# A change to a kernel

A Trainium2 kernel in raw Bass. Each change is traced through the code before it is run; then its result is given, and at the end why.

## The inputs

The reference program's inputs, by name, type and shape:

~~~text
x: float32 [32, 512, 640]
ctx_2048: float32 [32, 77, 1024]
L0_xattn_to_q_w: float32 [640, 640]
L0_xattn_to_k_w: float32 [1024, 640]
L0_xattn_to_v_w: float32 [1024, 640]
L0_xattn_to_k_object_w: float32 [1024, 640]
L0_xattn_to_v_object_w: float32 [1024, 640]
L0_xattn_to_k_others_w: float32 [1024, 640]
L0_xattn_to_v_others_w: float32 [1024, 640]
L0_xattn_to_k_ip_w: float32 [1024, 640]
L0_xattn_to_v_ip_w: float32 [1024, 640]
L0_xattn_to_out_w: float32 [640, 640]
L0_xattn_to_out_b: float32 [640]
~~~

## The kernel

This version passes the check below. Parts that the changes do not touch are left out, as marked.

~~~python
import concourse.bass as bass
from concourse import mybir
from contextlib import ExitStack
F32, F32R = mybir.dt.float32, mybir.dt.float32r
ALU = mybir.AluOpType
ACT = mybir.ActivationFunctionType
AX = mybir.AxisListType
B, S, C = 32, 512, 640
N_TXT, CA = 77, 1024
HD = 32
P = 128
CC = C // P
KC = CA // P
QT = S // P
HG = P // HD
GK = HG * N_TXT
SQ = 32
KB = -(-N_TXT // SQ)
REST = N_TXT - (KB - 1) * SQ
ROW = (HG - 1) * N_TXT + KB * SQ + 1
K_ROW = 80
CQ = C // (P // SQ)
CK = CA // (P // SQ)
SCALE = HD ** -0.5
TOK = B * N_TXT
HALF = C // 2
DMA = 16
TB = 256
BLOCKS = -(-TOK // TB)
LAST = TOK - (BLOCKS - 1) * TB
WSLOTS = 8
BANKS = 8
OUTS = 3
CTILES = TB // P
def orders(*steps):
    return [[(word[0], int(word[1:] or 0)) for word in step.split()] for step in steps]
TENSOR = orders("S V Q2 O-8 Q3 O-7",
                "S V O-8 Q2 O-7 Q3",
                "S V Q2 O-8 Q3 O-7",
                "S V Q2 O-8 Q3 O-7",
                "S V Q2 O-8 Q3 O-7")
SCALAR = orders("K U V S0 S1 S2 S3 S4 S5 S6 S7",
                "K U V S0 S1 S2 S3 S4 X5 X6 X7 X8 X9 S5 S6 S7 D2",
                "K U V S0 S1 S2 S3 S4 S5 S6 S7",
                "K U V S0 S1 S2 S3 S4 S5 S6 S7 X10 X11 X12 X13",
                "K X14 U V S0 S1 S2 S3 S4 S5 S6 S7 D3")
VECTOR = orders("P-9 M H W Z-9 R0 R1 T0 R2 T1 Q2 R3 T2 R4 T3 P-8 R5 T4 Z-8 R6 T5 Y5 Q3 R7 T6 Y6 T7 Y7",
                "P-7 M H W Z-7 R0 Y8 R1 T0 P-6 R2 T1 Z-6 R3 T2 Y9 R4 T3 Q2 T4 L5 L6 L7 L8 L9 P-5 R5 R6 T5 R7 Q3 T6 T7",
                "M H W Z-5 R0 R1 T0 R2 T1 Q2 R3 T2 R4 T3 P-4 R5 T4 Z-4 R6 T5 Y10 Q3 R7 T6 Y11 T7",
                "P-3 M H W Z-3 R0 R1 T0 Y12 R2 T1 Q2 R3 T2 R4 T3 P-2 R5 T4 Z-2 R6 T5 Y13 Q3 R7 T6 L10 T7 L11 L12",
                "P-1 Z-1 Y14 L13 M L14 W H R0 R1 T0 R2 T1 Q2 R3 T2 R4 T3 P0 R5 T4 R6 T5 Q3 R7 T6 T7 Z0")
POOL = orders("W N0 N1 N2 N3 N4 N5 N6 N7", "W N0 N1 N2 N3 N4 N5 N6 N7", "W N0 N1 N2 N3 N4 N5 N6 N7",
              "W N0 N1 N2 N3 N4 N5 N6 N7", "W N0 N1 N2 N3 N4 N5 N6 N7")
TENSOR_FIRST = orders("S Q2 Q3 F1 F2", "S Q2 F3 F4 Q3", "S V Q2 Q3 F5", "S V Q2 Q3")
SCALAR_FIRST = orders("S0 S1 S2 S3 S4 S5 S6 F1 S7 F2",
                      "S0 S1 S2 S3 S4 F3 X5 X6 X7 X8 X9 F4 S5 S6 S7 D2",
                      "K U V S0 S1 S2 S3 S4 S5 S6 S7 F5",
                      "K U V S0 S1 S2 S3 S4 S5 S6 S7 X10 X11 X12 X13")
VECTOR_FIRST = orders("M H R0 R1 T0 R2 T1 Q2 R3 T2 Q3 R4 T3 R5 T4 R6 T5 Y5 R7 T6 Y6 T7 Y7",
                      "M H R0 Y8 R1 T0 R2 T1 Q2 R3 T2 Y9 R4 T3 T4 L5 L6 L7 L8 L9 R5 R6 T5 R7 Q3 T6 T7",
                      "M H W R0 R1 T0 R2 T1 Q2 R3 T2 R4 T3 Q3 R5 T4 R6 T5 R7 T6 T7 Y10 Y11",
                      "M H W R0 R1 T0 Y12 R2 T1 Q2 R3 T2 R4 T3 Q3 R5 T4 R6 T5 Y13 R7 T6 L10 T7 L11 L12")
POOL_FIRST = orders("N0 N1 N2 N3 N4 N5 N6 F1 N7 F2", "N0 N1 N2 N3 N4 F3 F4 N5 N6 N7", "W N0 N1 N2 N3 N4 N5 N6 N7 F5",
                    "W N0 N1 N2 N3 N4 N5 N6 N7")
SYNC = orders("A C1 B", "A G-2 B", "A B", "A C2 B", "A G-1 B")
TENSOR_END = orders("O152 V156 V157 O153 E158 O154 E159 O155 O156 O157 O158 O159")[0]
VECTOR_LAST = orders("P-1 Z-1 M H W R0 R1 T0 P0 R2 T1 R3 T2 R4 T3 P1 R5 T4 R6 T5 P2 R7 T6 T7")[0]
VECTOR_END = orders("W157 Z150 Z151 Z152 P153 Z153 W158 P154 W159 Z154 P155 P156 Z155 P157 Z156 P158 Z157 P159 Z158 Z159")[0]
ROUNDS = B // 2
PHASES = CC * ROUNDS
XT = 3
def tokens_of(j):
    return LAST if j == BLOCKS - 1 else TB
def cross_attention(nc, x, ctx, wq, wk, wv, wo, bias, out):
    k_scratch = nc.dram_tensor("k_scratch", (C, TOK), F32, kind="Internal").ap()
    v_scratch = nc.dram_tensor("v_scratch", (TOK, C), F32, kind="Internal").ap()
    p_scratch = nc.dram_tensor("p_scratch", (4, KB, P, HG * P), F32, kind="Internal").ap()
    with ExitStack() as stack:
        def sbuf(name, shape, dtype=F32):
            return stack.enter_context(nc.sbuf_tensor(name, shape, dtype))
        kept = {
            "x_raw": sbuf("x_raw", [P, 2, S // SQ, CQ]),
            "wq": sbuf("wq_split", [P, 2, CC, C], F32R),
            "wo": sbuf("wo_split", [P, 2, CC, C], F32R),
            "kv_out": sbuf("kv_out", [P, OUTS, HALF]),
        }
        x_loaded = stack.enter_context(nc.semaphore("x_loaded"))
        x_v = x.rearrange("b (n q) (i c) -> b i q n c", q=SQ, i=P // SQ)
        out_v = out.rearrange("b (n q) (i c) -> b i q n c", q=SQ, i=P // SQ)
        project = project_context(nc, stack, ctx, wq, wk, wv, wo, kept, k_scratch, v_scratch, x_v, x_loaded)
        attend(nc, project, x_v, bias, out_v, kept, k_scratch, v_scratch, p_scratch, x_loaded)
def project_context(nc, stack, ctx, wq, wk, wv, wo, kept, k_scratch, v_scratch, x_v, x_loaded):
    def sem(name):
        return stack.enter_context(nc.semaphore(name))
    with ExitStack() as memory:
        def sbuf(name, shape, dtype=F32):
            return memory.enter_context(nc.sbuf_tensor(name, shape, dtype))
        I = P // SQ
        wq_s, wo_s = kept["wq"], kept["wo"]
        stage = kept["x_raw"][:, :, :, :].rearrange("p a n c -> p (a n c)").rearrange("p (w c) -> p w c", c=C)
        wk_s = sbuf("wk_split", [P, 2, KC, C], F32R)
        wv_s = sbuf("wv_split", [P, 2, KC, C], F32R)
        ctx_raw = sbuf("ctx_raw", [P, 2, TB // SQ, CK])
        ctx_turned = sbuf("ctx_turned", [P, 2, 2, TB])
        ctx_t = [sbuf(f"ctx_t{i}", [P, 2, KC, TB], F32R) for i in range(2)]
        kv_out = kept["kv_out"]
        bank = [memory.enter_context(nc.psum_tensor(f"p1_bank{i}", [P, 512], F32)) for i in range(BANKS)]
    LOADS = ([(wk, k, 2) for k in range(0, KC, 2)] + [(wv, k, 2) for k in range(0, KC, 2)]
             + [(wq, 0, 2), (wq, 2, 2), (wq, 4, 1)] + [(wo, 0, 2), (wo, 2, 2), (wo, 4, 1)])
    CHUNKS = [(load, dram, k0 + k) for load, (dram, k0, count) in enumerate(LOADS) for k in range(count)]
    WK, WV, WQ, WO = (range(a, b) for a, b in
                      ((0, KC), (KC, 2 * KC), (2 * KC, 2 * KC + CC), (2 * KC + CC, 2 * KC + 2 * CC)))
    SPLIT_INTO = [wk_s] * KC + [wv_s] * KC + [wq_s] * CC + [wo_s] * CC
    def staged(n):
        chunk = stage[:, n % WSLOTS, :]
        return chunk.rearrange("p (i k s) -> p k i s", i=I, s=SQ) if n in WO else chunk
    def split_part(n, part):
        chunk = SPLIT_INTO[n][:, part, CHUNKS[n][2], :]
        return chunk.rearrange("p (k i s) -> p k i s", i=I, s=SQ) if n in WO else chunk
    w_loaded = [sem(f"w_loaded{i}") for i in range(len(LOADS))]
    w_high, w_split = sem("w_high"), sem("w_split")
    first_loaded = [[sem(f"first_loaded{j}{i}") for i in range(2)] for j in range(2)]
    c_loaded = [sem(f"c_loaded{i}") for i in range(2)]
    t_turned, t_high, t_split = sem("t_turned"), sem("t_high"), sem("t_split")
    unit_done, unit_copied = sem("unit_done"), sem("unit_copied")
    unit_stored = [sem(f"unit_stored{i}") for i in range(OUTS)]
    ctx_v = ctx.rearrange("(n q) (i c) -> i q n c", q=SQ, i=I)
    TU = KC // 2
    VU = CTILES * 2
    def v_units(j):
        return [(t0, min(P, tokens_of(j) - t0), hf) for t0 in range(0, tokens_of(j), P) for hf in range(2)]
    def context_of(j):
        if j < BLOCKS - 1:
            return ctx_t[j % 2]
        flat = ctx_t[j % 2][:, :, :, :].rearrange("p a k t -> p (a k t)")[:, 0:2 * KC * LAST]
        return flat.rearrange("p (a k t) -> p a k t", a=2, k=KC)
    LATE_UNITS = [(BLOCKS - 2, u) for u in (2, 3)] + [(BLOCKS - 1, u) for u in range(VU)]
    LATE = (CC + VU) * BLOCKS - len(LATE_UNITS)
    def first_unit(kind, j):
        if j == BLOCKS - 1 and kind == "K":
            return LATE - CC
        if j < 2:
            return CC * j if kind == "K" else 2 * CC + VU * j
        return (CC + VU) * j + (CC if kind == "V" else 0)
    FIRST = [(j, m) for j in range(2) for m in range(CC - 1)] + [(0, CC - 1), (1, CC - 1)]
    def key_unit(j, m):
        return FIRST.index((j, m)) if j < 2 else first_unit("K", j) + m
    def turn_no(j, u):
        return 2 * u + j if j < 2 else TU * j + u
    def value_number(j, u):
        return LATE + LATE_UNITS.index((j, u)) if (j, u) in LATE_UNITS else first_unit("V", j) + u
    def early_units(j):
        return [u for u in range(VU) if (j, u) not in LATE_UNITS]
    def bank_of(n):
        return bank[n % BANKS]
    def wait_stored(eng, n):
        for i in range(OUTS):
            eng.wait_ge(unit_stored[i], DMA * len(range(i, n, OUTS)))
    def sync(sp):
        def load_block(j):
            if j >= 2:
                sp.wait_ge(t_turned, turn_no(j - 2, TU - 1) + 1)
            n0, n1 = j * TB // SQ, (j * TB + tokens_of(j)) // SQ
            for i in range(I):
                sp.dma_start(ctx_raw[i * SQ:(i + 1) * SQ, j % 2, 0:n1 - n0, :], ctx_v[i][:, n0:n1, :])\
                  .then_inc(c_loaded[j % 2], DMA)
        def load_weights(which):
            for load in which:
                dram, k0, count = LOADS[load]
                n = CHUNKS.index((load, dram, k0))
                if n + count > WSLOTS:
                    sp.wait_ge(w_split, n + count - WSLOTS)
                w0 = n % WSLOTS
                if dram is wo:
                    for w in range(count):
                        sp.dma_start(stage[:, (n + w) % WSLOTS, :], wo[(k0 + w) * P:(k0 + w + 1) * P, :])\
                          .then_inc(w_loaded[load], DMA)
                else:
                    rows = dram.rearrange("(i k s) c -> i s k c", i=I, s=SQ)
                    for i in range(I):
                        sp.dma_start(stage[i * SQ:(i + 1) * SQ, w0:w0 + count, :], rows[i][:, k0:k0 + count, :])\
                          .then_inc(w_loaded[load], DMA)
        def load_first_halves(half):
            c0 = half * CK // 2
            for j in range(2):
                n0 = j * TB // SQ
                for i in range(I):
                    sp.dma_start(ctx_raw[i * SQ:(i + 1) * SQ, j, :, c0:c0 + CK // 2],
                                 ctx_v[i][:, n0:n0 + TB // SQ, c0:c0 + CK // 2]).then_inc(first_loaded[j][half], DMA)
        load_first_halves(0)
        load_weights(range(0, 2))
        load_first_halves(1)
        load_weights(range(2, 4))
        load_weights(range(4, 8))
        load_block(2)
        load_weights(range(8, 11))
        load_block(3)
        load_weights(range(11, 14))
        load_block(4)
        sp.wait_ge(w_split, len(CHUNKS))
        for i in range(I):
            sp.dma_start(kept["x_raw"][i * SQ:(i + 1) * SQ, 0, :, :], x_v[0][i]).then_inc(x_loaded, DMA)
        for j in range(5, BLOCKS):
            load_block(j)
    def gpsimd(pool):
        def store_key(j, m):
            n, tokens = key_unit(j, m), tokens_of(j)
            pool.wait_ge(unit_copied, n + 1)
            pool.dma_start(k_scratch[m * P:(m + 1) * P, bass.ds(j * TB, tokens)],
                           kv_out[:, n % OUTS, 0:tokens]).then_inc(unit_stored[n % OUTS], DMA)
        def store_value(j, u):
            t0, rows, hf = v_units(j)[u]
            n = value_number(j, u)
            pool.wait_ge(unit_copied, n + 1)
            pool.dma_start(v_scratch[bass.ds(j * TB + t0, rows), hf * HALF:(hf + 1) * HALF],
                           kv_out[0:rows, n % OUTS, :]).then_inc(unit_stored[n % OUTS], DMA)
        def store_values(j):
            for u in early_units(j):
                store_value(j, u)
        for j, m in FIRST:
            store_key(j, m)
        store_values(0)
        store_values(1)
        for j in range(2, BLOCKS):
            for m in range(CC):
                store_key(j, m)
            if j < BLOCKS - 1:
                store_values(j)
        return lambda i: store_value(*LATE_UNITS[i])
    def scalar(act):
        def split_weights(which):
            for n in which:
                load, dram, _ = CHUNKS[n]
                act.wait_ge(w_loaded[load], DMA * (LOADS[load][2] if dram is wo else I))
                nc.scalar.activation(split_part(n, 0), staged(n),
                                     ACT.Copy).then_inc(w_high, 1)
        def context_high(j, u):
            tokens = tokens_of(j)
            if j >= 2:
                act.wait_ge(unit_done, first_unit("V", j - 2) + VU)
            act.wait_ge(t_turned, turn_no(j, u) + 1)
            nc.scalar.activation(context_of(j)[:, 0, 2 * u:2 * u + 2, 0:tokens],
                                 ctx_turned[:, turn_no(j, u) % 2, :, 0:tokens], ACT.Copy).then_inc(t_high, 1)
        def keys_out(j, m):
            n, tokens = key_unit(j, m), tokens_of(j)
            act.wait_ge(unit_done, n + 1)
            if n >= OUTS:
                act.wait_ge(unit_stored[n % OUTS], DMA * (n // OUTS))
            nc.scalar.activation(kv_out[:, n % OUTS, 0:tokens], bank_of(n)[:, 0:tokens],
                                 ACT.Copy, scale=SCALE).then_inc(unit_copied, 1)
        def value_out(j, u, late_bank=None):
            n, rows = value_number(j, u), v_units(j)[u][1]
            source = bank_of(n) if n < LATE else late_bank
            act.wait_ge(unit_done, n + 1)
            act.wait_ge(unit_stored[n % OUTS], DMA * (n // OUTS))
            nc.scalar.activation(kv_out[0:rows, n % OUTS, :], source[0:rows, 0:HALF],
                                 ACT.Copy).then_inc(unit_copied, 1)
        def values_out(j):
            for u in early_units(j):
                value_out(j, u)
        for u in range(TU):
            for j in range(2):
                context_high(j, u)
            split_weights(WK[2 * u:2 * u + 2])
        split_weights(WV[0:6])
        for j, m in FIRST[0:2]:
            keys_out(j, m)
        split_weights(WV[6:8])
        for j, m in FIRST[2:]:
            keys_out(j, m)
        values_out(0)
        for u in range(TU):
            context_high(2, u)
        values_out(1)
        for j in range(2, BLOCKS):
            for m in range(CC):
                keys_out(j, m)
                if m < TU and j < BLOCKS - 1:
                    context_high(j + 1, m)
                if j == 2:
                    split_weights(WQ[m:m + 1])
                if j == 3:
                    split_weights(WO[m:m + 1])
            if j < BLOCKS - 1:
                values_out(j)
        return lambda i, late_bank: value_out(*LATE_UNITS[i], late_bank)
    def vector(dve):
        def split_weights(which):
            for n in which:
                dve.wait_ge(w_high, n + 1)
                nc.vector.tensor_tensor(split_part(n, 1), staged(n), split_part(n, 0).bitcast(F32),
                                        ALU.subtract).then_inc(w_split, 1)
        def turn_context(j, u):
            n = tokens_of(j) // SQ
            if j < 2 and u % (TU // 2) == 0:
                dve.wait_ge(first_loaded[j][u // (TU // 2)], DMA * I)
            if j >= 2 and u == 0:
                dve.wait_ge(c_loaded[j % 2], DMA * I * (j // 2))
            if turn_no(j, u) >= 2:
                dve.wait_ge(t_split, turn_no(j, u) - 1)
            blocks_in = ctx_raw[:, j % 2, 0:n, 2 * u * SQ:2 * (u + 1) * SQ]
            nc.vector.transpose(ctx_turned[:, turn_no(j, u) % 2, :, 0:n * SQ].rearrange("p k (n q) -> p k n q", q=SQ),
                                blocks_in.rearrange("p n (k q) -> p k n q", q=SQ)).then_inc(t_turned, 1)
        def context_low(j, u):
            tokens = tokens_of(j)
            dve.wait_ge(t_high, turn_no(j, u) + 1)
            nc.vector.tensor_tensor(context_of(j)[:, 1, 2 * u:2 * u + 2, 0:tokens],
                                    ctx_turned[:, turn_no(j, u) % 2, :, 0:tokens],
                                    context_of(j)[:, 0, 2 * u:2 * u + 2, 0:tokens].bitcast(F32),
                                    ALU.subtract).then_inc(t_split, 1)
        def next_context(j):
            turn_context(j, 0)
            for u in range(TU):
                if u + 1 < TU:
                    turn_context(j, u + 1)
                context_low(j, u)
# ... lines 317 to 323 left out
        next_context(2)
        for j in range(2, BLOCKS):
            for m in range(CC):
                if m < TU and j < BLOCKS - 1:
                    turn_context(j + 1, m)
                    context_low(j + 1, m)
# ... lines 330 to 333 left out
    def tensor(pe):
        PASSES = ((0, 0), (1, 0), (0, 1))
        def clear_bank(n):
            if n >= BANKS:
                pe.wait_ge(unit_copied, n - BANKS + 1)
        def keys_part(j, m, k):
            tokens, n = tokens_of(j), key_unit(j, m)
            if k == 0:
                clear_bank(n)
            if m == 0 and k % 2 == 0:
                pe.wait_ge(t_split, turn_no(j, k // 2) + 1)
            for i, (a, b) in enumerate(PASSES):
                last = nc.tensor.matmul(bank_of(n)[:, 0:tokens], wk_s[:, a, k, m * P:(m + 1) * P],
                                        context_of(j)[:, b, k, 0:tokens], start=k == 0 and i == 0,
                                        stop=k == KC - 1 and i == 2)
            if k == KC - 1:
                last.then_inc(unit_done, 1)
        def keys(j):
            for m in range(CC):
                for k in range(KC):
                    keys_part(j, m, k)
        def value_unit(j, u, late_bank=None):
            t0, rows, hf = v_units(j)[u]
            n = value_number(j, u)
            into = bank_of(n) if n < LATE else late_bank
            if n < LATE:
                clear_bank(n)
            for k in range(KC):
                for i, (a, b) in enumerate(PASSES):
                    last = nc.tensor.matmul(into[0:rows, 0:HALF], context_of(j)[:, a, k, t0:t0 + rows],
                                            wv_s[:, b, k, hf * HALF:(hf + 1) * HALF],
                                            start=k == 0 and i == 0, stop=k == KC - 1 and i == 2)
            last.then_inc(unit_done, 1)
        def values(j):
            if j == 0:
                pe.wait_ge(w_split, WV[-1] + 1)
            for u in early_units(j):
                value_unit(j, u)
# ... lines 372 to 379 left out
        values(1)
        for j in range(2, BLOCKS):
            keys(j)
            if j < BLOCKS - 1:
                values(j)
        return lambda i, late_bank: value_unit(*LATE_UNITS[i], late_bank)
    return {"sync": sync, "gpsimd": gpsimd, "scalar": scalar, "vector": vector, "tensor": tensor,
            "unit_done": unit_done, "unit_copied": unit_copied, "wait_stored": wait_stored,
            "late": LATE, "units": (CC + VU) * BLOCKS}
def attend(nc, project, x_v, bias, out_v, kept, k_scratch, v_scratch, p_scratch, x_loaded):
    with ExitStack() as stack:
        def sbuf(name, shape, dtype=F32):
            return stack.enter_context(nc.sbuf_tensor(name, shape, dtype))
        def sem(name):
            return stack.enter_context(nc.semaphore(name))
# ... lines 395 to 414 left out
        bias_t = sbuf("bias_t", [P, CC])
        pv_raw = kept["kv_out"][:, :, :].rearrange("p u c -> p (u c)")[:, 0:S]
        ring_bank = [stack.enter_context(nc.psum_tensor(f"p2_ring{i}", [P, 512], F32)) for i in range(2)]
        s_bank = stack.enter_context(nc.psum_tensor("p2_scores", [P, HG + 2, 512], F32))
# ... lines 419 to 432 left out
        GROUPS = CC * B
        FIRST_HALF, SECOND_HALF = (2, 3), (0, 1)
        END = (GROUPS - 2, GROUPS - 1)
        LATE = project["late"]
        def heads_of(t):
            return probs[:, t, 0:GK].rearrange("p (h k) -> p h k", k=N_TXT)
        def tiles_of(columns):
            return columns.rearrange("p (t i q) -> p t i q", t=QT, q=SQ)
        def rows_of(columns):
            return columns.rearrange("p (i t q) -> p t i q", t=QT, q=SQ)
        def squares_of(t):
            whole = probs[:, t, :]
            return bass.AP(whole.tensor, whole.offset, [whole.ap[0], [N_TXT, HG], [SQ, KB], [1, SQ]])
        def end_columns(e, part):
            return o_t[(B - 1) % 2][:, part, CC - 2 + e, :].rearrange("p (i c) -> p i c", c=P)
        def end_values(e):
            return x_t[:, 0, e, 0:KB * P].bitcast(F32).rearrange("p (k c) -> p k c", k=KB)
        def score_place(second, t, h):
            if not second:
                return h, t * N_TXT
            if h < 2:
                return HG + h, t * N_TXT
            return 2 * (t // 2) + h - 2, (QT + t % 2) * N_TXT
        def negmax_of(second, t, h):
            if not second:
                return neg_first[:, h, t:t + 1]
            if h < 2:
                return neg_second[:, h, t:t + 1]
            row, column = divmod(2 * (2 * (t // 2) + h - 2) + t % 2, QT)
            return neg_second[:, 2 + row, column:column + 1]
        def steps(order, k, first=None):
            m, r = divmod(k, CC)
            table = order[r]
            if k < len(TENSOR_FIRST) and order is not SYNC:
                table = first[k]
            elif order is VECTOR and k == PHASES - 1:
                table = VECTOR_LAST
            for kind, off in table:
# ... lines 471 to 479 left out
                elif kind in "VWKU":
                    index = k
                    valid = k >= 2
                else:
                    index = off
                    valid = True
# ... lines 486 to 488 left out
        for phase in range(PHASES):
            for kind, index in steps(TENSOR, phase, TENSOR_FIRST):
                if kind == "V":
                    ring += [("V", 2 * phase - 4), ("V", 2 * phase - 3)]
# ... lines 493 to 495 left out
        place = {use: i for i, use in enumerate(ring)}
        def bank_of(kind, n):
            return ring_bank[place[kind, n] % 2]
        block = stack.enter_context(nc.Block())
        @block.sync
        def _(sp):
            project["sync"](sp)
            def load_k(b):
                sp.dma_start(k_sb[b % 2][:, :, 0:N_TXT],
                             k_scratch[:, b * N_TXT:(b + 1) * N_TXT].rearrange("(g p) t -> p g t", p=P))\
                  .then_inc(k_loaded[b % 2], DMA)
            def load_v(n):
                b, g = divmod(n, CC)
                sp.dma_start(v_sb[:, g, :], v_scratch[b * N_TXT:(b + 1) * N_TXT, g * P:(g + 1) * P])\
                  .then_inc(v_loaded[g], DMA)
            def store_out(b, i):
                sp.wait_ge(out_turned, CC * (b + 1))
                sp.dma_start(out_v[b][i], out_blocks[i * SQ:(i + 1) * SQ, :, :]).then_inc(out_stored, DMA)
            def load_end_values(e):
                g, t0 = CC - 2 + e, (B - 1) * N_TXT
                heads = slice(g * P, (g + 1) * P)
                for i in range(P // SQ):
                    sp.dma_start(end_values(e)[i * SQ:(i + 1) * SQ, 0:KB - 1, :],
                                 v_scratch[t0:t0 + (KB - 1) * SQ, heads].rearrange("(k s) c -> s k c", s=SQ))\
                      .then_inc(v_end_loaded, DMA)
                    sp.dma_start(end_values(e)[i * SQ:i * SQ + REST, KB - 1, :],
                                 v_scratch[t0 + (KB - 1) * SQ:t0 + N_TXT, heads]).then_inc(v_end_loaded, DMA)
            def write_probs(n):
                sp.wait_ge(probs_turned, QT * (n + 1))
                sp.dma_start(p_scratch[n % 4].rearrange("k p c -> p k c"),
                             turned[n % 2][:, :, :, :, :].rearrange("p k h t q -> p k (h t q)"))\
                  .then_inc(probs_written[n % 2], DMA)
            def read_probs(n):
                sp.wait_ge(probs_written[n % 2], DMA * (n // 2 + 1))
                for k in range(KB):
                    rows = min(SQ, N_TXT - k * SQ)
                    sp.dma_start(probs_t[n % 2][k * SQ:k * SQ + rows, :, :, :].rearrange("p i h c -> p i (h c)"),
                                 p_scratch[n % 4, k].rearrange("(i p) c -> p i c", p=SQ)[0:rows])\
                      .then_inc(probs_read[n % 2], DMA)
            for i in range(P // SQ):
                sp.dma_start(bias_t[i * SQ:(i + 1) * SQ, :], bias.rearrange("(i k s) -> i s k", i=P // SQ, s=SQ)[i],
                             allow_slow_non_contiguous=True)\
                  .then_inc(bias_loaded, DMA)
            sp.wait_ge(project["unit_done"], LATE)
            project["wait_stored"](sp, LATE - CC)
            load_k(0)
            for n in range(CC):
                load_v(n)
            for k in range(PHASES):
                for kind, index in steps(SYNC, k):
                    if kind == "A":
                        if k >= 2:
                            sp.wait_ge(pv_done, 2 * k - 2)
                            for n in (2 * k + 1, 2 * k + 2):
                                if n < END[0]:
                                    load_v(n)
                        if k >= 1:
                            read_probs(2 * k - 2)
                            read_probs(2 * k - 1)
                        if k == CC:
                            project["wait_stored"](sp, project["units"])
                        if k == PHASES - 1:
                            sp.wait_ge(q_done, GROUPS)
                            load_end_values(0)
                            load_end_values(1)
                    elif kind == "B":
                        for n in (2 * k, 2 * k + 1):
                            if n < END[0]:
                                write_probs(n)
                    elif kind == "C":
                        if index >= 2:
                            sp.wait_ge(s_done, CC * (index - 1))
                        load_k(index)
                    elif kind == "G":
                        for i in range(P // SQ):
                            store_out(index, i)
            for i in range(P // SQ):
                store_out(B - 2, i)
            for i in (0, 1):
                store_out(B - 1, i)
            sp.wait_ge(out_stored, DMA * (P // SQ) * B)
        @block.gpsimd
        def _(pool):
            late_store = project["gpsimd"](pool)
            late_store(0)
            nc.gpsimd.memset(probs[:, :, GK:ROW], 0.0).then_inc(probs_zero, 1)
            def normalise(n, t):
                pool.wait_ge(rsum_ready, QT * n + t + 1)
                nc.gpsimd.tensor_tensor(heads_of(t), heads_of(t),
                                        rsum[:, n % 2, t, :].unsqueeze(2).to_broadcast([P, HG, N_TXT]),
                                        ALU.mult).then_inc(probs_ready, 1)
            def ot_low_part(n):
                b, g = divmod(n, CC)
                pool.wait_ge(ot_high, n + 1)
                nc.gpsimd.tensor_tensor(o_t[b % 2][:, 1, g, :], pv_raw, o_t[b % 2][:, 0, g, :].bitcast(F32),
                                        ALU.subtract).then_inc(ot_low_first, 1)
            for k in range(PHASES):
                for kind, index in steps(POOL, k, POOL_FIRST):
                    if kind == "N":
                        normalise(2 * k + index // QT, index % QT)
                    elif kind == "W":
                        ot_low_part(2 * k - 4)
                    elif kind == "F":
                        late_store(index)
            ot_low_part(GROUPS - 4)
        @block.scalar
        def _(act):
            late_evacuation = project["scalar"](act)
            def load_x(b):
                for i in range(P // SQ):
                    act.wait_ge(xt_turned, CC * b)
                    act.dma_start(x_blocks[i * SQ:(i + 1) * SQ, :, :], x_v[b][i]).then_inc(x_loaded, DMA)
            def exps(n, t):
                if t == 0:
                    act.wait_ge(max_ready, 3 * (n // 2) + (3 if n % 2 else 2))
                if n > 0:
                    act.wait_ge(probs_turned, QT * (n - 1) + t + 1)
                for h in range(HG):
                    at, column = score_place(n % 2, t, h)
                    last = nc.scalar.activation(heads_of(t)[:, h, :], s_bank[:, at, column:column + N_TXT],
                                                ACT.Exp, bias=negmax_of(n % 2, t, h),
                                                accum_out=sums[:, n % 2, t, h:h + 1])
                last.then_inc(exp_done, 1)
            def copy_values(n):
                act.wait_ge(pv_done, n + 1)
                if n > 0:
                    act.wait_ge(ot_low_first, n // 2)
                if n == 0:
                    project["wait_stored"](act, project["units"] - 1)
                nc.scalar.activation(pv_raw, bank_of("V", n)[:, :], ACT.Copy).then_inc(pv_copied, 1)
            def ot_high_part(n, source):
                b, g = divmod(n, CC)
                if n % 2:
                    act.wait_ge(pv_done, n + 1)
                else:
                    act.wait_ge(pv_copied, n // 2 + 1)
                nc.scalar.activation(o_t[b % 2][:, 0, g, :], source, ACT.Copy).then_inc(ot_high, 1)
            def end_high_part(e):
                act.wait_ge(pv_done, END[e] + 1)
                nc.scalar.activation(end_columns(e, 0), s_bank[:, 0:HG, 0:P], ACT.Copy).then_inc(ot_high, 1)
            def xt_high_part(b, c):
                act.wait_ge(xt_turned, CC * b + c + 1)
                if b > 0:
                    act.wait_ge(q_done, CC * b)
                nc.scalar.activation(x_t[:, 0, c, :], x_turned[b % XT][:, c, :], ACT.Copy).then_inc(xt_high, 1)
            for c in range(CC):
                xt_high_part(0, c)
            late_evacuation(0, bank_of("F", 0))
            load_x(1)
            for k in range(PHASES):
                for kind, index in steps(SCALAR, k, SCALAR_FIRST):
                    if kind == "S":
                        exps(2 * k + index // QT, index % QT)
                    elif kind == "K":
                        copy_values(2 * k - 4)
                    elif kind == "U":
                        ot_high_part(2 * k - 4, pv_raw)
                    elif kind == "V":
                        ot_high_part(2 * k - 3, bank_of("V", 2 * k - 3)[:, :])
                    elif kind == "F":
                        late_evacuation(index, bank_of("F", index))
                    elif kind == "X":
                        xt_high_part(*divmod(index, CC))
                    elif kind == "D":
                        load_x(index)
            copy_values(GROUPS - 4)
            ot_high_part(GROUPS - 4, pv_raw)
            ot_high_part(GROUPS - 3, bank_of("V", GROUPS - 3)[:, :])
            end_high_part(0)
            end_high_part(1)
            for i in (2, 3):
                act.wait_ge(out_turned, CC * B)
                act.dma_start(out_v[B - 1][i], out_blocks[i * SQ:(i + 1) * SQ, :, :]).then_inc(out_stored, DMA)
        @block.vector
        def _(dve):
            project["vector"](dve)
            def first_maxima(k):
                dve.wait_ge(s_done, 2 * k + 2)
                nc.vector.tensor_reduce(neg_first[:, :, :],
                                        s_bank[:, 0:HG, 0:QT * N_TXT].rearrange("p h (t k) -> p h t k", k=N_TXT),
                                        AX.X, ALU.max, negate=True).then_inc(max_ready, 1)
                nc.vector.tensor_reduce(neg_second[:, 2:HG, :].rearrange("p a (b t) -> p (a b) t", t=2),
                                        s_bank[:, 0:HG, QT * N_TXT:(QT + 2) * N_TXT]
                                        .rearrange("p h (t k) -> p h t k", k=N_TXT),
                                        AX.X, ALU.max, negate=True).then_inc(max_ready, 1)
            def second_maxima():
                nc.vector.tensor_reduce(neg_second[:, 0:2, :],
                                        s_bank[:, HG:HG + 2, 0:QT * N_TXT].rearrange("p h (t k) -> p h t k", k=N_TXT),
                                        AX.X, ALU.max, negate=True).then_inc(max_ready, 1)
            def reciprocals(n, t):
                dve.wait_ge(exp_done, QT * n + t + 1)
                nc.vector.reciprocal(rsum[:, n % 2, t, :], sums[:, n % 2, t, :]).then_inc(rsum_ready, 1)
            def turn_probs(n, t):
                if n == 0 and t == 0:
                    dve.wait_ge(probs_zero, 1)
                dve.wait_ge(probs_ready, QT * n + t + 1)
                if t == 0 and n >= 2:
                    dve.wait_ge(probs_written[n % 2], DMA * (n // 2))
                nc.vector.transpose(turned[n % 2][:, :, :, t, :].rearrange("p k h q -> p h k q"),
                                    squares_of(t)).then_inc(probs_turned, 1)
            def copy_q(n):
                dve.wait_ge(q_done, n + 1)
                if n >= 2:
                    dve.wait_ge(s_done, n - 1)
                halves = [slice(2, QT), slice(0, 2)] if n % (2 * CC) == CC else [slice(0, QT)]
                for part in halves:
                    nc.vector.tensor_copy(tiles_of(q_t[n % 2][:, :])[:, part],
                                          rows_of(bank_of("Q", n)[:, :])[:, part])\
                      .then_inc(q_ready if part is halves[-1] else q_half, 1)
            def ot_low_part(n):
                b, g = divmod(n, CC)
                dve.wait_ge(ot_high, n + 1)
                nc.vector.tensor_tensor(o_t[b % 2][:, 1, g, :], bank_of("V", n)[:, :],
                                        o_t[b % 2][:, 0, g, :].bitcast(F32),
                                        ALU.subtract).then_inc(ot_low_second, 1)
            def end_low_part(e):
                dve.wait_ge(ot_high, END[e] + 1)
                nc.vector.tensor_tensor(end_columns(e, 1), s_bank[:, 0:HG, 0:P], end_columns(e, 0).bitcast(F32),
                                        ALU.subtract).then_inc(ot_low_second, 1)
            def turn_x(b, c):
                if c == 0:
                    dve.wait_ge(x_loaded, DMA * (P // SQ) * (b + 1))
                if b == 2 and c == 0:
                    dve.wait_ge(project["unit_done"], project["units"])
                if b >= XT:
                    dve.wait_ge(out_turned, CC * (b - XT) + c + 1)
                nc.vector.transpose(x_turned[b % XT][:, c, :].rearrange("p (n q) -> p n q", q=SQ),
                                    x_blocks[:, :, c * SQ:(c + 1) * SQ]).then_inc(xt_turned, 1)
            def xt_low_part(b, c):
                dve.wait_ge(xt_high, CC * b + c + 1)
                nc.vector.tensor_tensor(x_t[:, 1, c, :], x_turned[b % XT][:, c, :], x_t[:, 0, c, :].bitcast(F32),
                                        ALU.subtract).then_inc(xt_low, 1)
            def add_output(n):
                b, k = divmod(n, CC)
                if n == 0:
                    dve.wait_ge(bias_loaded, DMA * (P // SQ))
                dve.wait_ge(out_done, n + 1)
                tile = x_turned[b % XT][:, k, :]
                nc.vector.scalar_tensor_tensor(tile, bank_of("O", n)[:, :], bias_t[:, k:k + 1], tile,
                                               ALU.add, ALU.add).then_inc(out_added, 1)
            def turn_output(n):
                b, k = divmod(n, CC)
                dve.wait_ge(out_added, n + 1)
                if b > 0:
                    dve.wait_ge(out_stored, DMA * (P // SQ) * b)
                nc.vector.transpose(out_blocks[:, :, k * SQ:(k + 1) * SQ],
                                    x_turned[b % XT][:, k, :].rearrange("p (n q) -> p n q", q=SQ))\
                  .then_inc(out_turned, 1)
# ... lines 744 to 781 left out
        def _(pe):
            late_unit = project["tensor"](pe)
            PASSES = ((0, 0), (1, 0), (0, 1))
            def clear_bank(kind, n):
                i = place[kind, n]
                if i < 2:
                    pe.wait_ge(project["unit_copied"], LATE - BANKS + (i - LATE) % BANKS + 1)
                    return
                was, earlier = ring[i - 2]
                if was == "F":
                    pe.wait_ge(project["unit_copied"], LATE + earlier + 1)
                elif was == "Q":
                    pe.wait_ge(q_ready, earlier + 1)
                elif was == "O":
                    pe.wait_ge(out_added, earlier + 1)
                elif earlier % 2:
                    pe.wait_ge(ot_low_second, (earlier + 1) // 2)
                else:
                    pe.wait_ge(pv_copied, earlier // 2 + 1)
            def project_q(n):
                b, g = divmod(n, CC)
                clear_bank("Q", n)
                for c in range(CC):
                    if g == 0:
                        pe.wait_ge(xt_low, CC * b + c + 1)
                    for i, (w, a) in enumerate(PASSES):
                        last = nc.tensor.matmul(bank_of("Q", n)[:, :], wq_s[:, w, c, g * P:(g + 1) * P],
                                                x_t[:, a, c, :], start=c == 0 and i == 0, stop=c == CC - 1 and i == 2)
                last.then_inc(q_done, 1)
            def score_tile(n, t):
                b, g = divmod(n, CC)
                for h in range(HG):
                    rows = slice(h * HD, (h + 1) * HD)
                    at, column = score_place(n % 2, t, h)
                    last = nc.tensor.matmul(s_bank[:, at, column:column + N_TXT],
                                            q_t[n % 2][rows, t * P:(t + 1) * P], k_sb[b % 2][rows, g, 0:N_TXT],
                                            start=True, stop=True)
                return last
            def scores(n):
# ... lines 821 to 826 left out
                if in_halves:
                    pe.wait_ge(q_half, n // (2 * CC) + 1)
                else:
                    pe.wait_ge(q_ready, n + 1)
                pe.sem_inc(scores_clear, 1)
# ... lines 832 to 841 left out
            def sum_values(n):
                b, g = divmod(n, CC)
                clear_bank("V", n)
                pe.wait_ge(v_loaded[g], DMA * (b + 1))
                pe.wait_ge(probs_read[n % 2], DMA * KB * (n // 2 + 1))
                for h in range(HG):
                    last = nc.tensor.matmul(bank_of("V", n)[h * HD:(h + 1) * HD, :], v_sb[:, g, h * HD:(h + 1) * HD],
                                            probs_t[n % 2][:, :, h, :], start=True, stop=True)
                last.then_inc(pv_done, 1)
            def sum_end_values(e):
                if e == 0:
                    pe.wait_ge(v_end_loaded, DMA * 4 * (P // SQ))
                    pe.wait_ge(exp_done, QT * GROUPS)
                else:
                    pe.wait_ge(ot_low_second, END[0] // 2 + 1)
                pe.wait_ge(probs_turned, QT * (END[e] + 1))
                pe.sem_inc(scores_clear, 1)
                for k in range(KB):
                    for h in range(HG):
                        for i in range(P // SQ):
                            rows = slice(i * SQ, i * SQ + (SQ if k < KB - 1 else REST))
                            last = nc.tensor.matmul(s_bank[h * HD:(h + 1) * HD, i, 0:P],
                                                    end_values(e)[rows, k, h * HD:(h + 1) * HD],
                                                    turned[e][rows, k, h, :, :],
                                                    start=k == 0, stop=k == KB - 1)
                last.then_inc(pv_done, 1)
            def wait_values(n):
                if n in END:
                    pe.wait_ge(ot_low_second, END[0] // 2 + 1 + n - END[0])
                elif n % 2:
                    pe.wait_ge(ot_low_second, n // 2 + 1)
                else:
                    pe.wait_ge(ot_low_first, n // 2 + 1)
            def project_out(n):
                b, k = divmod(n, CC)
                clear_bank("O", n)
                for c in range(CC):
# ... lines 879 to 885 left out
                    for i, (o, w) in enumerate(PASSES):
                        last = nc.tensor.matmul(bank_of("O", n)[:, :], wo_s[:, w, c, k * P:(k + 1) * P],
                                                o_t[b % 2][:, o, c, :], start=c == 0 and i == 0,
                                                stop=c == CC - 1 and i == 2)
                last.then_inc(out_done, 1)
            clear_bank("F", 0)
            late_unit(0, bank_of("F", 0))
            project_q(0)
            project_q(1)
            pe.wait_ge(project["unit_copied"], LATE)
            for phase in range(PHASES):
                for kind, index in steps(TENSOR, phase, TENSOR_FIRST):
                    if kind == "S":
                        scores(2 * phase)
# ... lines 900 to 907 left out
                    elif kind == "F":
                        clear_bank("F", index)
                        late_unit(index, bank_of("F", index))
            for kind, n in TENSOR_END:
                if kind == "V":
# ... lines 913 to 917 left out
_INS = ["x", "ctx_2048", "L0_xattn_to_q_w", "L0_xattn_to_k_w", "L0_xattn_to_v_w", "L0_xattn_to_out_w",
        "L0_xattn_to_out_b"]
def kernel(**inputs):
# ... lines 921 to 926 left out
    x, ctx, wq, wk, wv, wo, bias = (
        nc.dram_tensor(f"in_{n}", arrays[f"in_{n}"].shape, F32, kind="ExternalInput").ap() for n in _INS)
    out = nc.dram_tensor("out", (B, S, C), F32, kind="ExternalOutput").ap()
# ... lines 930 to 933 left out
~~~

## The check

Each version is built for the chip and then run in the instruction-level simulator with its race detector on. The run must end, and the outputs must be finite and agree with the reference within bounds. A version can fail by a data race, a semaphore race, a deadlock, NaN or inf, wrong values, a read of memory that it has not written, or a refusal by the build. The simulator fills memory that was never written with NaN and refuses most reads of bytes that still belong to an earlier tile.

## Change 1, to the kernel above

~~~diff
--- before.py
+++ after.py
@@ -51,17 +51,17 @@
                 "P-1 Z-1 Y14 L13 M L14 W H R0 R1 T0 R2 T1 Q2 R3 T2 R4 T3 P0 R5 T4 R6 T5 Q3 R7 T6 T7 Z0")
 POOL = orders("W N0 N1 N2 N3 N4 N5 N6 N7", "W N0 N1 N2 N3 N4 N5 N6 N7", "W N0 N1 N2 N3 N4 N5 N6 N7",
               "W N0 N1 N2 N3 N4 N5 N6 N7", "W N0 N1 N2 N3 N4 N5 N6 N7")
-TENSOR_FIRST = orders("S Q2 Q3 F1 F2", "S Q2 F3 F4 Q3", "S V Q2 Q3 F5", "S V Q2 Q3")
+TENSOR_FIRST = orders("S Q2 Q3 F1 F2", "S Q2 F3 F4 Q3", "S V Q2 Q3 F5", "S F6 V Q2 Q3")
 SCALAR_FIRST = orders("S0 S1 S2 S3 S4 S5 S6 F1 S7 F2",
                       "S0 S1 S2 S3 S4 F3 X5 X6 X7 X8 X9 F4 S5 S6 S7 D2",
                       "K U V S0 S1 S2 S3 S4 S5 S6 S7 F5",
-                      "K U V S0 S1 S2 S3 S4 S5 S6 S7 X10 X11 X12 X13")
+                      "F6 K U V S0 S1 S2 S3 S4 S5 S6 S7 X10 X11 X12 X13")
 VECTOR_FIRST = orders("M H R0 R1 T0 R2 T1 Q2 R3 T2 Q3 R4 T3 R5 T4 R6 T5 Y5 R7 T6 Y6 T7 Y7",
                       "M H R0 Y8 R1 T0 R2 T1 Q2 R3 T2 Y9 R4 T3 T4 L5 L6 L7 L8 L9 R5 R6 T5 R7 Q3 T6 T7",
-                      "M H W R0 R1 T0 R2 T1 Q2 R3 T2 R4 T3 Q3 R5 T4 R6 T5 R7 T6 T7 Y10 Y11",
-                      "M H W R0 R1 T0 Y12 R2 T1 Q2 R3 T2 R4 T3 Q3 R5 T4 R6 T5 Y13 R7 T6 L10 T7 L11 L12")
+                      "M H W R0 R1 T0 R2 T1 Q2 R3 T2 R4 T3 Q3 R5 T4 R6 T5 R7 T6 T7",
+                      "M H W R0 R1 T0 Y10 R2 T1 Y11 R3 T2 Q2 R4 T3 Y12 R5 T4 R6 T5 Y13 Q3 R7 T6 L10 T7 L11 L12")
 POOL_FIRST = orders("N0 N1 N2 N3 N4 N5 N6 F1 N7 F2", "N0 N1 N2 N3 N4 F3 F4 N5 N6 N7", "W N0 N1 N2 N3 N4 N5 N6 N7 F5",
-                    "W N0 N1 N2 N3 N4 N5 N6 N7")
+                    "F6 W N0 N1 N2 N3 N4 N5 N6 N7")
 SYNC = orders("A C1 B", "A G-2 B", "A B", "A C2 B", "A G-1 B")
 TENSOR_END = orders("O152 V156 V157 O153 E158 O154 E159 O155 O156 O157 O158 O159")[0]
 VECTOR_LAST = orders("P-1 Z-1 M H W R0 R1 T0 P0 R2 T1 R3 T2 R4 T3 P1 R5 T4 R6 T5 P2 R7 T6 T7")[0]
@@ -134,7 +134,7 @@
             return ctx_t[j % 2]
         flat = ctx_t[j % 2][:, :, :, :].rearrange("p a k t -> p (a k t)")[:, 0:2 * KC * LAST]
         return flat.rearrange("p (a k t) -> p a k t", a=2, k=KC)
-    LATE_UNITS = [(BLOCKS - 2, u) for u in (2, 3)] + [(BLOCKS - 1, u) for u in range(VU)]
+    LATE_UNITS = [(BLOCKS - 2, u) for u in (1, 2, 3)] + [(BLOCKS - 1, u) for u in range(VU)]
     LATE = (CC + VU) * BLOCKS - len(LATE_UNITS)
     def first_unit(kind, j):
         if j == BLOCKS - 1 and kind == "K":
@@ -147,6 +147,10 @@
         return FIRST.index((j, m)) if j < 2 else first_unit("K", j) + m
     def turn_no(j, u):
         return 2 * u + j if j < 2 else TU * j + u
+    def out_slot(n):
+        return n % OUTS if n < LATE + 5 else OUTS - 1
+    def stored_before(slot, n):
+        return DMA * len([i for i in range(n) if out_slot(i) == slot])
     def value_number(j, u):
         return LATE + LATE_UNITS.index((j, u)) if (j, u) in LATE_UNITS else first_unit("V", j) + u
     def early_units(j):
@@ -155,7 +159,7 @@
         return bank[n % BANKS]
     def wait_stored(eng, n):
         for i in range(OUTS):
-            eng.wait_ge(unit_stored[i], DMA * len(range(i, n, OUTS)))
+            eng.wait_ge(unit_stored[i], stored_before(i, n))
     def sync(sp):
         def load_block(j):
             if j >= 2:
@@ -207,13 +211,13 @@
             n, tokens = key_unit(j, m), tokens_of(j)
             pool.wait_ge(unit_copied, n + 1)
             pool.dma_start(k_scratch[m * P:(m + 1) * P, bass.ds(j * TB, tokens)],
-                           kv_out[:, n % OUTS, 0:tokens]).then_inc(unit_stored[n % OUTS], DMA)
+                           kv_out[:, out_slot(n), 0:tokens]).then_inc(unit_stored[out_slot(n)], DMA)
         def store_value(j, u):
             t0, rows, hf = v_units(j)[u]
             n = value_number(j, u)
             pool.wait_ge(unit_copied, n + 1)
             pool.dma_start(v_scratch[bass.ds(j * TB + t0, rows), hf * HALF:(hf + 1) * HALF],
-                           kv_out[0:rows, n % OUTS, :]).then_inc(unit_stored[n % OUTS], DMA)
+                           kv_out[0:rows, out_slot(n), :]).then_inc(unit_stored[out_slot(n)], DMA)
         def store_values(j):
             for u in early_units(j):
                 store_value(j, u)
@@ -245,15 +249,15 @@
             n, tokens = key_unit(j, m), tokens_of(j)
             act.wait_ge(unit_done, n + 1)
             if n >= OUTS:
-                act.wait_ge(unit_stored[n % OUTS], DMA * (n // OUTS))
-            nc.scalar.activation(kv_out[:, n % OUTS, 0:tokens], bank_of(n)[:, 0:tokens],
+                act.wait_ge(unit_stored[out_slot(n)], stored_before(out_slot(n), n))
+            nc.scalar.activation(kv_out[:, out_slot(n), 0:tokens], bank_of(n)[:, 0:tokens],
                                  ACT.Copy, scale=SCALE).then_inc(unit_copied, 1)
         def value_out(j, u, late_bank=None):
             n, rows = value_number(j, u), v_units(j)[u][1]
             source = bank_of(n) if n < LATE else late_bank
             act.wait_ge(unit_done, n + 1)
-            act.wait_ge(unit_stored[n % OUTS], DMA * (n // OUTS))
-            nc.scalar.activation(kv_out[0:rows, n % OUTS, :], source[0:rows, 0:HALF],
+            act.wait_ge(unit_stored[out_slot(n)], stored_before(out_slot(n), n))
+            nc.scalar.activation(kv_out[0:rows, out_slot(n), :], source[0:rows, 0:HALF],
                                  ACT.Copy).then_inc(unit_copied, 1)
         def values_out(j):
             for u in early_units(j):
@@ -549,6 +553,8 @@
                             for n in (2 * k + 1, 2 * k + 2):
                                 if n < END[0]:
                                     load_v(n)
+                        if k == 1:
+                            sp.wait_ge(project["unit_done"], LATE + 3)
                         if k >= 1:
                             read_probs(2 * k - 2)
                             read_probs(2 * k - 1)
@@ -621,7 +627,7 @@
                 if n > 0:
                     act.wait_ge(ot_low_first, n // 2)
                 if n == 0:
-                    project["wait_stored"](act, project["units"] - 1)
+                    project["wait_stored"](act, project["units"] - 2)
                 nc.scalar.activation(pv_raw, bank_of("V", n)[:, :], ACT.Copy).then_inc(pv_copied, 1)
             def ot_high_part(n, source):
                 b, g = divmod(n, CC)
~~~

### Trace

1. The diff, in order.
- TENSOR_FIRST, SCALAR_FIRST and POOL_FIRST gain an "F6" in phase 3. On tensor it follows S; on scalar and pool it comes first.
- VECTOR_FIRST moves Y10 and Y11 from phase 2 into phase 3, and Q2 and Q3 of phase 3 later.
- LATE_UNITS gains (8, 1), so LATE changes.
- `out_slot` and `stored_before` replace `n % OUTS` and `n // OUTS` in stores and evacuations, and `stored_before` replaces `len(range(i, n, OUTS))` in `wait_stored`.
- SYNC at k == 1 waits for `unit_done` at LATE + 3.
- `copy_values(0)` waits for units - 2 instead of units - 1.

2. Numbers. TOK = 2464, BLOCKS = 10, LAST = 160, units = 90. There are seven late units, so LATE = 83. Block 8 values start at 77, and its only early unit is u = 0 (77). Keys of block 9 start at LATE - CC = 78 and run to 82. Late units are 83 to 89: F0..F2 = (8,1..3), F3..F6 = (9,0..3). Tensor, scalar and pool all run 77, then 78..82, then F0..F6, so the counts `unit_done` and `unit_copied` rise in unit order.

3. Slots. Units up to 87 keep n % 3: 83→2, 84→0, 85→1, 86→2, 87→0. Units 88 and 89 both get slot 2. Totals are 30, 29 and 31, summing to 90. For n = 83, `stored_before(2, 83)` counts 2, 5, ..., 80: 27, the same as 83 // 3. Can a mixed DMA count satisfy a wait early? A slot is rewritten only after every earlier store from it has its full 16, so no two stores of one semaphore are in flight. That agrees with the Trainium skill's page on DMA, where only the full 16 means the data landed.

4. Does `pv_raw` hit an unfinished store? It is the first 512 of 960 columns: slot 0 (0..319) and part of slot 1 (320..511). Slot 2 starts at 640. `copy_values(0)` waits for units 0..87, the last being F4, which pool stores in phase 1. Units 88 and 89 go to slot 2 only, so the weaker wait is enough.

5. F5 and F6 on scalar. F5 needs 86 stored (pool F3, phase 1). F6 needs 88 stored, which pool issues after N7 of phase 2. N7 needs R7, which needs scalar S7 of phase 2, all before scalar reaches F6. No cycle there.

6. The ring, with printed parts only; the lines that append Q, O and F, and those of `steps`, are partly left out. The order by the tables is F0 Q0 Q1 Q2 Q3 F1 F2 Q4 F3 F4 Q5 V0 V1 Q6 Q7 F5 F6 V2 V3 Q8 Q9. F6 follows Q7 on its bank: it waits for `q_ready` 8, vector Q3 of phase 2. V2 follows F5: `unit_copied` 89, scalar end of phase 2. V3 follows F6: `unit_copied` 90, scalar start of phase 3. Q8 waits for `pv_copied` 2 (scalar K, phase 3), Q9 for `ot_low_second` 2 (vector W, phase 3). Later uses shift bank parity, but `bank_of` and `clear_bank` read `place`.

7. Could scalar F6 stall the S before it on tensor? In the passing order scalar already ran V of phase 3 before its exps, and that V needs tensor's V after S. So tensor S cannot depend on exps of phase 3, and F6 between S and V fits.

8. The first two ring uses. `LATE - BANKS + (i - LATE) % BANKS + 1` gives 81 for i = 0 and 82 for i = 1: units 80 and 81, the last users of banks 0 and 1. The score banks stay behind `pe.wait_ge(project["unit_copied"], LATE)`.

9. Memory reuse. The late units now read `wv_s` and ctx_t[1] until F6. Y10 waits for `unit_done` 90, and tensor F6 comes right after S, so Y10 after T0 is reachable and x_turned[2] is guarded. What else in phase 3 might write over those bytes? Scalar and pool writes come after their own F6. Vector W waits for `ot_high` 4, after scalar F6. M, H, R and T rewrite tiles used since phase 0. SP in phase 3 waits for `pv_done` 4, and V3 comes after F6 on the in-order tensor queue. o_t[1] first comes with n = 5 in phase 4.

10. Block 8 (ctx_t[0]) is now read until F2 rather than F1. `read_probs(0)` used to be ordered through pool's F1 before N7; F2 comes after N7, so that chain no longer reaches. The new wait for 86 covers units 83..85. Phase 1 work on vector follows `s_done` 4, hence F2. The gap left is vector Y7 at the end of phase 0: T7 orders it after F1 but not F2, and it writes x_turned[1], c = 2. Does that lie in ctx_t[0]? Y5 and Y6 write the same buffer with no order against F1, and that passed, so their 4 KiB are outside it. The phase 2 allocations are left out (lines 395 to 414), so the third slice cannot be placed exactly; nothing printed puts it there.

11. F0 now reads tokens 0..127 of block 8 too. In `[P, 2, KC, TB]` these are 512-byte runs alternating with tokens 128..255, which were already live at that point, so any sizeable overlay would have raced before.

12. Scratch reads. `load_k(0)` and the first `load_v` wait for units 0..77 and read tokens 0..76. At k = 4 the `load_v` loads reach b = 2. Late rows begin at token 2048, and SP waits for all 90 stores at k = 5; pool's F6 is in phase 3, so that is met.

13. Vector phase 3. Y10 needs `load_x(2)`, issued in phase 1. X10..X13 need Y10..Y13 and `q_done` 10; Q9 needs only W. Q2 and Q3 on vector feed V4, V5 and scores of phase 4. L10 follows X10. No cycle.

14. New operands have the same engines and memories as before: ScalarE from PSUM to `kv_out`, pool DMA from SBUF. Growth in space is nil.

15. No printed line leads to a fault. The riskiest new access is `read_probs(0)` against F2's reading of ctx_t[0], closed by `sp.wait_ge(project["unit_done"], LATE + 3)`; what stays open is Y7 in the unseen layout, a possible race only. The forecast is a pass.

Verdict before the run: it passes the check (chance of passing: 85 in 100).

### Result

The version passed the check. It also gave the right result on a Trainium2 chip.

## Why change 1 passed

A near version failed with a data race:

~~~text
RaceCondition: Single-core race (core 0)
WRITE(probs_t1) without proper synchronization with prior op READ(ctx_t0) which is PE instruction #2135, but this WRITE is only synchronized with PE instructions through #2132. The current op is SDMA packets on HWDGE queue of SP (qSPDynamicHW) engines 0,1,2,3,4,5,6,7,8,9,10,11,12,13,14,15 (#117 on engine 0).
Prior Instruction I-16048 :  PE Matmult out=[dt.float32@p2_ring0_set:[[512, 128], [1, 320]]] in=[dt.float32r@wv_split_set+5440:[[10240, 128], [1, 320]], dt.float32r@ctx_t0_set+128:[[4096, 128], [1, 128]]] start_tensor_calc=False stop_tensor_calc=False tile_size=(128, 128) tile_position=(0, 0) 
[cut]
~~~

From that version to this one:

~~~diff
--- before.py
+++ after.py
@@ -554,4 +554,6 @@
                                 if n < END[0]:
                                     load_v(n)
+                        if k == 1:
+                            sp.wait_ge(project["unit_done"], LATE + 3)
                         if k >= 1:
                             read_probs(2 * k - 2)
~~~

The easiest place to break was the third late unit. With `for u in (1, 2, 3)`, F0 to F2 are units 83 to 85 and all read `ctx_t[0]`. At k = 1 SP issues `read_probs(0)` and `read_probs(1)`. Earlier on SP, `write_probs(1)` waits for `probs_turned` 8, hence N7. In "N0 N1 N2 N3 N4 N5 N6 F1 N7 F2" pool's F1 stands before N7 and F2 after it, so that chain orders F1's matmuls but not F2's.

The near version lacks only `sp.wait_ge(project["unit_done"], LATE + 3)`. Its message shows a DMA on SP's queue writing `probs_t1`, which is `read_probs(1)`, against a matmul reading `ctx_t0_set+128` with `wv_split_set+5440`. Token offset 128 and 5440 = 8 · 640 + 320 (low part, k = 0, second half) give unit (8, 3), which is F2. Synchronization ends at #2132, likely F1's last matmul, three before #2135.

LATE + 3 = 86 completions cover units 0 to 85. The rule comes from code and message: a write into reused bytes must be ordered after their last reader. The Trainium skill's PSUM page adds that an increment attached to the matmul fires on completion.

The trace in hindsight. The forecast was right. Step 10 decided it: pool's F2 comes after N7, the old chain stops at F1, and the wait for 86 covers 83 to 85. Step 15 names "`read_probs(0)` against F2's reading of ctx_t[0]"; the tile in the message is `probs_t1`, so the pair shown is `read_probs(1)`. The same wait covers both. The other numbers recount: LATE 83, slot totals 30, 29 and 31, first ring waits 81 and 82, F6 after Q7 on its bank. Step 10's Y7 and step 11's overlay rested on unseen layout; the race detector's pass settles both for the simulator, and the chip gave the right result. Step 10 errs on Y6: vector's R7 stands before it and waits for `exp_done` 8, hence for scalar's S7, which follows scalar's F1 in "S6 F1 S7 F2". Y6 was therefore ordered after F1, and by step 10's argument only Y5's 2 KiB is shown to lie outside `ctx_t[0]`. Steps 6 and 9 also leaned on the partly unseen `steps`.

To carry over. When a late matmul is added that reads a buffer whose bytes are reused, follow each later writer's waits back to that last matmul; a chain that reached the former last reader may end one unit short.
